# A change to a kernel

A Trainium2 kernel in raw Bass. Each change is traced through the code before it is run; then its result is given, and at the end why.

## The inputs

From the reference program:

~~~python
kernel_name = 'mk_adj_resnorm_d2_adj_r2_55b89d'
~~~

The reference program's inputs, by name, type and shape:

~~~text
x: float32 [8, 1024, 384]
adj: float32 [8, 1024, 1024]
L0_gnn_wq: float32 [384, 384]
L0_gnn_bq: float32 [384]
L0_gnn_wk: float32 [384, 384]
L0_gnn_bk: float32 [384]
L0_gnn_wv: float32 [384, 384]
L0_gnn_bv: float32 [384]
L0_gnn_wo: float32 [384, 384]
L0_gnn_bo: float32 [384]
L0_gnn_w1: float32 [384, 1536]
L0_gnn_b1: float32 [1536]
L0_gnn_w2: float32 [1536, 384]
L0_gnn_b2: float32 [384]
L0_gnn_alpha1: float32 [384]
L0_gnn_gamma1: float32 [384]
L0_gnn_alpha2: float32 [384]
L0_gnn_gamma2: float32 [384]
L1_gnn_Wq: float32 [384, 384]
L1_gnn_bq: float32 [384]
L1_gnn_Wk: float32 [384, 384]
L1_gnn_bk: float32 [384]
L1_gnn_Wv: float32 [384, 384]
L1_gnn_bv: float32 [384]
L1_gnn_beta: float32 []
~~~

## The kernel

This version passes the check below. Parts that the changes do not touch are left out, as marked.

~~~python
from contextlib import ExitStack
import concourse.bass as bass
from concourse import mybir
F32 = mybir.dt.float32
F32R = mybir.dt.float32r
ALU = mybir.AluOpType
ACT = mybir.ActivationFunctionType
P = 128
B, N, D = 8, 1024, 384
FF = 1536
QT = N // P
KT = D // P
CH = 512
NC = N // CH
TPC = CH // P
FT = FF // P
HEADS = (8, 12)
HD = (D // HEADS[0], D // HEADS[1])
GROUP = (2, 4)
VCOL = (64, 32)
RMS_EPS, LN_EPS = 1e-6, 1e-5
MASKED = -9e15
BIG = 3.0e38
STEPS = [QT * h for h in HEADS]
STEP0 = [0, STEPS[0]]
NSTEP = sum(STEPS)
GROUPS = [STEPS[l] // GROUP[l] for l in (0, 1)]
GROUP0 = [0, GROUPS[0]]
NGROUP = sum(GROUPS)
QK = 2 * KT
FIRST_UNITS = [("x", k, 0) for k in range(KT)] + [("qk", u, 0) for u in range(2)]
UNITS = (FIRST_UNITS + [("v", t, 0) for t in range(2)]
# ... lines 33 to 39 left out
PROJ = len(UNITS[0])
SPLIT = PROJ - QT
VLATE = PROJ - TPC
LATE = (4, 3)
PE_LATE = ({-3: (0, 1), -1: (2, 3)}, {-3: (1,), -2: (2, 3)})
DVE_LATE = ({-2: (0, 1), -1: (2,), 0: (3,)}, {-3: (1,), -2: (2, 3)})
NEXT = KT + 2
TR = 2 * NC * KT
HU = NC * FT
LAST = 4
HIDDEN_AHEAD = 3
YS = HU - LAST - 1
ROOTS = 4 * QT
AHEAD = 3
TS = AHEAD + 1
PTS = 8
AS = 2
ADJ_USES = QT // AS
NORM_STEPS = (6, 10, 14)
NORM_LAST = (7, 8, 9)
def done(l, kind, i, c):
    return UNITS[l].index((kind, i, c)) + 1
def splits_through(l, n):
    return sum(kind != "v" for kind, _, _ in UNITS[l % 2][0:n + 1])
def bank_of(l, n):
    if n >= VLATE - 2 * l:
        return (7, 4, 5, 6, 4, 7)[n - VLATE + 2] if l == 1 else (6, 4, 5, 7)[n - VLATE]
    return ((7, 4, 5, 6, 0, 1, 2, 3) if l == 1 else (2, 3, 0, 1, 4, 5, 6, 7))[n % 8]
def last_in_bank(l, n, bank):
    return max((m for m in range(n) if bank_of(l, m) == bank), default=None)
def head_tile(h):
    return h // (P // HD[1])
EXTRA = HEADS[0] - 2
TAIL = 64 - HD[0]
def pair_col(is_k, part, pair):
    return ((2 * is_k + part) * HEADS[0] // 2 + pair) * N
def stack_col(is_k, h):
    return (is_k * HEADS[1] + h) * N
STACK_ROWS = (((0, 0), (1, 32)), ((0, 0), (1, 64)))
SHIFTED_TO = (64, 32)
HELPED = (5, 12)
SHIFTS = {("qk", 3, 1): 0, ("qk", 4, 1): 1, ("qk", 5, 1): 2}
COPIES = ([(u, 1, (0, 1)) for u in range(QK)],
          [(u, 0, (part,)) for part in range(2) for u in range(4)]
          + [(u, 1, (part,)) for u in range(QK) for part in range(2)])
BIASES = 2 * 4 + 2 + 2
def halved(layer, m):
    return layer == 1 and m <= 1
def stack_dmas(layer, m, is_k):
    moves = []
    for c in range(NC if halved(layer, m) else 1):
        if layer == 0:
            for half in range(2):
                for part in range(2):
                    moves.append((64 * half + HD[0], TAIL, part, pair_col(is_k, part, HEADS[0] // 2 - 1),
                                  64 * half + TAIL * m, c))
        else:
            for j in range(P // HD[1]):
                for part, row in STACK_ROWS[is_k]:
                    moves.append((j * HD[1], HD[1], part, stack_col(is_k, m * (P // HD[1]) + j), row, c))
    a, b = HELPED
    return [move + (int((i + 1) * a // b > i * a // b and not (halved(layer, m) and move[-1] == 0)),)
            for i, move in enumerate(moves)]
def stack_sem(layer, m, is_k):
    if (layer, m) == (1, 1):
        return 3 + is_k
    return 2 if (layer, m, is_k) == (1, KT - 1, 1) else is_k
def staged(layer, m, s, queue):
    tiles = [(l, i) for l in range(layer + 1) for i in range(KT if l < layer else m + 1)]
    return 16 * sum(d[-1] == queue for l, i in tiles for w in range(2) if stack_sem(l, i, w) == s
                    for d in stack_dmas(l, i, w))
def gnn_kernel(nc, x, adj, wq0, bq0, wk0, bk0, wv0, bv0, wo, bo, w1, b1, w2, b2, al1, ga1, al2, ga2,
               wq1, bq1, wk1, bk1, wv1, bv1, beta, out):
    with ExitStack() as ctx:
        def sb(name, shape, dt=F32, at=ctx):
            return at.enter_context(nc.sbuf_tensor(name, shape, dt))
        def sem(name):
            return ctx.enter_context(nc.semaphore(name))
        def dram(name, shape):
            return nc.dram_tensor(name, shape, F32, kind="Internal").ap()
        d_qk = dram("split_qk", [2, KT, 2, P, 2 * KT * P])
        d_v = dram("split_v", [2, P, 2 * KT * D])
        d_o = dram("split_o", [P, 2 * KT * D])
        d_ff = dram("split_ff", [FT, P, 2 * 2 * KT * P])
        X = sb("X", [P, QT, D])
        O = sb("O", [P, QT, D])
        V = sb("V", [P, QT, D])
        bvb = sb("bvb", [P, 2, D])
        rowsc = sb("rowsc", [P, 6, D])
        bo_b, b2_b, al1_b, ga1_b, al2_b, ga2_b = (rowsc[:, i, :] for i in range(6))
        small = sb("small", [P, 4 * KT + FT + 4])
        bqk = small[:, 0:4 * KT].rearrange("p (l w m) -> p l w m", l=2, w=2)
# ... lines 132 to 136 left out
        OT = sb("OT", [P, 2, P])
        stat = sb("stat", [P, QT, 13])
        first = ExitStack()
        sb("below_R0", [P, 16 * N], at=first)
        R0 = sb("R0", [P, KT * D], at=first)
        sb("below_T0", [P, 4 * N - KT * D], at=first)
        T0 = sb("T0", [P, TS, N], at=first)
        first.close()
        arena = sb("arena", [P, 24 * N], F32R)
# ... lines 146 to 152 left out
        PT = sb("PT", [P, PTS, QT, P], at=attn)
        T = sb("T", [P, TS, N], at=attn)
        sb("below_wqk", [P, P + P], at=attn)
        maskt = sb("maskt", [P, N], at=attn)
        A = sb("A", [P, AS, N], at=attn)
        attn.close()
        ffn = ExitStack()
        hT = sb("hT", [P, LAST, 2, CH], F32R, ffn)
        xT1 = sb("xT1", [P, NC, 2, KT, CH], F32R, ffn)
        sb("below_wos", [P, 2 * KT * D], at=ffn)
        wos = sb("wos", [P, 2, KT, D], F32R, ffn)
        ffn.close()
        hs = V[:, 0:KT, :].rearrange("p k n -> p (k n)")[:, 0:2 * CH].rearrange("p (i n) -> p i n", i=2)
        sq = V[:, KT, :]
        ps = ctx.enter_context(nc.psum_tensor("ps", [P, 8, CH], F32))
        def f32(ap):
            return ap.bitcast(F32)
        raw = [r_.rearrange("p k n -> p (k n)") for r_ in (V[:, 0:KT, :], V[:, KT:2 * KT, :], O[:, 0:KT, :])]
        consts_in = sem("consts_in")
        bias_in = sem("bias_in")
        ident_zero = sem("ident_zero")
        consts_ready = sem("consts_ready")
        pconst_ready = sem("pconst_ready")
        raw_in = [sem(f"raw_in{i}") for i in range(3)]
        w_scaled = sem("w_scaled")
        w_hi = sem("w_hi")
        w_lo = sem("w_lo")
        split_out = sem("split_out")
        bvb_in = sem("bvb_in")
        later_in = sem("later_in")
        later_step = sem("later_step")
        later_out = sem("later_out")
        x_in = [sem(f"x_in{t}") for t in range(QT)]
        wqk_in = [sem(f"wqk_in{i}") for i in range(4)]
        wv_in = sem("wv_in")
        proj_ready = sem("proj_ready")
        proj_hi = sem("proj_hi")
        proj_done = sem("proj_done")
        stacked = [[sem(f"stacked_{w}_{e}") for w in ("q", "k", "last", "mid_q", "mid_k")] for e in ("sync", "gpsimd")]
        shifted = [sem("shifted_q"), sem("shifted_k")]
        adj_in = [sem(f"adj_in{i}") for i in range(AS)]
        mask_step = sem("mask_step")
        mask_ready = sem("mask_ready")
        scores_ready = sem("scores_ready")
        sum_ready = sem("sum_ready")
        exp_ready = sem("exp_ready")
        pt_ready = sem("pt_ready")
        pt_evacA = sem("pt_evacA")
        pt_evacB = [sem("pt_evacB_vector"), sem("pt_evacB_scalar")]
        pv_ready = sem("pv_ready")
        ot_evac = sem("ot_evac")
        ob_half = sem("ob_half")
        ob_ready = sem("ob_ready")
        recip_ready = sem("recip_ready")
        norm_done = sem("norm_done")
        wo_in = sem("wo_in")
        ff_in = [sem(f"ff_in{f}") for f in range(FT)]
        tr_ready = sem("tr_ready")
        tr_hi = sem("tr_hi")
        tr_lo = sem("tr_lo")
        ao_ready = sem("ao_ready")
        xbo_ready = sem("xbo_ready")
# ... lines 215 to 237 left out
        def rows(w):
            return w.rearrange("(k p) n -> p k n", p=P)
        PIECES = []
        for l, (wq_, wk_, wv_) in enumerate(((wq0, wk0, wv0), (wq1, wk1, wv1))):
            order = "cols" if l else "pairs"
            PIECES.append((rows(wq_), float(HD[l]) ** -0.5, [d_qk[l, m, 0] for m in range(KT)], order))
# ... lines 244 to 247 left out
        for i in range(FT // KT):
            fs = range(i * KT, (i + 1) * KT)
            PIECES.append((rows(w1)[:, :, i * D:(i + 1) * D], None, [d_ff[f][:, 0:half] for f in fs], "cols"))
            PIECES.append((rows(w2)[:, i * KT:(i + 1) * KT, :], None, [d_ff[f][:, half:2 * half] for f in fs], "tiles"))
        PW = 2 * KT * D
        EARLY = 3
        LATER = [6, *range(7, len(PIECES)), 3, 4, 5]
        IN_START = 2
        def split_at():
            return arena[:, 16 * N + KT * D:16 * N + KT * D + PW]
        def third_unit(i):
            return arena[:, 20 * N + i * 2 * KT * P:20 * N + (i + 1) * 2 * KT * P]
        def raw_at(i):
            return raw[i] if i < EARLY else R0[:]
        def split_view(i, part):
            s = split_at()
            kind = PIECES[i][3]
            if kind == "cols":
                return s.rearrange("p (m h k c) -> p h k m c", m=KT, h=2, k=KT)[:, part]
            if kind == "rows":
                return s.rearrange("p (h k n) -> p h k n", h=2, k=KT)[:, part]
            return s.rearrange("p (f h n) -> p h f n", f=KT, h=2)[:, part]
        def raw_view(i):
            v = raw_at(i)
            if PIECES[i][3] == "cols":
                return v.rearrange("p (k m c) -> p k m c", k=KT, m=KT)
            return v.rearrange("p (k n) -> p k n", k=KT)
        def split_parts(i, part):
# ... lines 276 to 281 left out
            for a in range(2):
                pair = heads[:, :, 0:EXTRA * HD[0]].rearrange("p k (m a c) -> p a k m c", a=2, c=HD[0])[:, a]
                tail = heads[:, :, (EXTRA + a) * HD[0]:(EXTRA + a + 1) * HD[0]].rearrange("p k (m c) -> p k m c", c=TAIL)
                for src, at in ((pair, slice(64 * a, 64 * a + HD[0])), (tail, slice(64 * a + HD[0], 64 * (a + 1)))):
                    out_.append((units[:, :, :, at], src[:, :, 0:2, :]))
                    out_.append((third[:, :, at], src[:, :, 2, :]))
            return out_
        def piece_outs(i):
            return len(PIECES[i][2])
        EARLY_OUT = 16 * sum(piece_outs(i) for i in range(EARLY))
        def later_out_through(k):
            return 16 * sum(piece_outs(i) for i in LATER[0:k + 1])
        def stack(is_k, h):
            c = stack_col(is_k, h)
            return arena[0:96, c:c + N]
        def half_rows(is_k, part, h):
            r, c = 64 * (h % 2), pair_col(is_k, part, h // 2)
            return arena[r:r + HD[0], c:c + N]
        def v_cols(layer, h):
            return slice(h * HD[layer], (h + 1) * HD[layer])
        def last_of_group(layer, s):
            return s < STEPS[layer] and s % GROUP[layer] == GROUP[layer] - 1
        def wait_alone(eng, sem_, value):
            eng.wait_ge(sem_, value)
            eng.sem_inc(waits_passed, 1)
        def unit_weights(sp, l, u):
            sp.dma_start(f32(wqk[:, u % 4, :]), d_qk[l, u // 2, u % 2]).then_inc(wqk_in[u % 4], 16)
        def first_weights(sp, l, units):
            for u in units:
                if u < 2:
                    unit_weights(sp, l, u)
            sp.dma_start(f32(wv[:]).rearrange("p h k n -> p (h k n)"), d_v[l]).then_inc(wv_in, 16)
            for u in units:
                if u >= 2:
                    unit_weights(sp, l, u)
        def store_and_next(sp, b, t):
            sp.wait_ge(x_free, b * QT + t + 1)
            nb = (b + 1) % B
            sp.dma_start(X[:, t, :], x[nb, t * P:(t + 1) * P, :]).then_inc(x_in[t], 16)
            sp.wait_ge(out_ready, b * QT + t + 1)
            sp.dma_start(out[b, t * P:(t + 1) * P, :], O[:, t, :]).then_inc(out_done[t], 16)
        def copy_stacks(eng, b, l, u, chunk, parts, mine):
            m, is_k = u // 2, u % 2
            cols = slice(chunk * CH, (chunk + 1) * CH) if halved(l, m) else slice(0, N)
            n = done(l, "qk", u, chunk)
            if l == 1 and m == KT - 1 and parts == (0,):
                for queue in range(2):
                    wait_alone(eng, stacked[queue][3 + is_k], b * staged(1, KT - 1, 3 + is_k, queue) + staged(1, 1, 3 + is_k, queue))
                wait_alone(eng, shifted[is_k], b * KT + 2)
            if parts == (0,):
                wait_alone(eng, proj_hi, b * 2 * SPLIT + l * SPLIT + splits_through(l, n - 1))
            else:
                wait_alone(eng, proj_done, b * 2 * PROJ + l * PROJ + n)
            for row, n, part, col, at, c, queue in stack_dmas(l, m, is_k):
                if queue == mine and part in parts and (c == chunk or not halved(l, m)):
                    eng.dma_start(f32(arena[at:at + n, col + cols.start:col + cols.stop]),
                                  f32(staging(l, u, part)[row:row + n, cols])
                                  ).then_inc(stacked[queue][stack_sem(l, m, is_k)], 16)
        def shift_unit(copy, u):
            is_k, at = u % 2, SHIFTED_TO[u % 2]
            for j in range(P // HD[1]):
                col = stack_col(is_k, u // 2 * (P // HD[1]) + j)
                mm = copy(arena[at:at + HD[1], col:col + N], f32(staging(1, u, 0)[j * HD[1]:(j + 1) * HD[1], :]))
            mm.then_inc(shifted[is_k], 1)
        def wait_stacks(eng, b, l, m, is_k):
            s_ = stack_sem(l, m, is_k)
            for s in (is_k, 2) if s_ == 2 else (s_,):
                for queue in range(2):
                    eng.wait_ge(stacked[queue][s], b * staged(1, KT - 1, s, queue) + staged(l, m, s, queue))
        def o_space(i):
            return O[:].rearrange("p t n -> p (t n)")[:, i * N:(i + 1) * N]
        def staging(l, u, part):
            if l != 1:
                return arena[:, pair_col(u % 2, part, u // 2):pair_col(u % 2, part, u // 2) + N]
            if u // 2 == 1:
                c = stack_col(u % 2, HEADS[1] - 2 + part)
                return arena[:, c:c + N]
            if u != QK - 1:
                return stg[:, u % 2, part, :]
            return o_space(2 * part).bitcast(F32R)
        def adj_rows(l, t):
            return o_space(1) if l == 1 and t == 0 else A[:, (t + 1 - l) % AS, :]
        def t_slot(l, s):
            if l == 0:
                return T0[:, s % TS, :]
            return PT[:, 2 + s, :, :].rearrange("p k q -> p (k q)") if s < 2 else T[:, s % TS, :]
        def pt_slot(i):
            return (i + PTS // 2) % PTS
        def acts_b(l, i):
            return i % 4 == 1 if l == 1 else i % 2 == 1
        def scores_at(l, i):
            ahead = ((3,), (3, 4), (), (3,))[i % 4] if l == 1 else (AHEAD,)
            return [i + a for a in ahead if i + a < STEPS[l]]
        def exps_at(l, i):
            ahead = ((2,), (2, 3), (), (2,))[i % 4] if l == 1 and i >= 0 else (2,)
            return [i + a for a in ahead if i + a < STEPS[l]]
        def products_at(l, i):
            g = (i - l) // GROUP[l] - 1
            return g if (i - l) % GROUP[l] == 0 and 0 <= g < GROUPS[l] else None
        def t_bank(i, part):
            return 4 + (2 * i + part) % 3
        def pt_half(l, i, part):
            dst, src = PT[:, pt_slot(i), :, :], ps[:, t_bank(i, part), :]
            if l == 0:
                return dst[:, :, part * 64:part * 64 + 64], src.rearrange("p (k q) -> p k q", k=QT)
            return dst[:, part * 4:part * 4 + 4, :], src.rearrange("p (k q) -> p k q", k=4)
        def evacs_b(l, i, by):
            return sum(acts_b(l, j) == by for j in range(i))
        def wait_evac_b(eng, b, l, i, by):
            count = sum(evacs_b(l_, STEPS[l_], by) for l_ in (0, 1))
            eng.wait_ge(pt_evacB[by], b * count + l * evacs_b(0, STEPS[0], by) + evacs_b(l, i, by))
        def copied_at(l, i):
            G = GROUP[l]
            return i // G - 1 if G < i < STEPS[l] + G and i % G == G - 1 else None
        def scaled_at(l, i):
            return copied_at(l, i - l)
        def rms(link, b, idx, t, gain):
            nc.vector.wait_ge(rms_ready, b * 2 * QT + idx + 1)
            link(nc.vector.scalar_tensor_tensor(out=O[:, t, :], in0=O[:, t, :], scalar=stat[:, t, 2:3], in1=gain,
                                                op0=ALU.mult, op1=ALU.mult))
        def row_stats(src, t):
            nc.vector.bn_stats(stat[:, t, 4:10], src).then_inc(stats_step, 1)
        def row_variance(b, idx, t):
            wait_alone(nc.vector, stats_step, b * 2 * QT + idx + 1)
            nc.vector.bn_aggr(stat[:, t, 10:12], stat[:, t, 4:10]).then_inc(var_ready, 1)
        def norms_at(i):
            tiles = [(t, NORM_LAST if t == QT - 1 else NORM_STEPS) for t in range(QT)]
            return [(t, part) for t, after in tiles for part in range(3) if i == (t + 1) * HEADS[1] - 1 + after[part]]
        def layer_norm(b, src, dst, idx, t):
            nc.vector.wait_ge(ln_ready, b * 2 * QT + idx + 1)
            return nc.vector.tensor_scalar(dst, src, stat[:, t, 10:11], stat[:, t, 12:13], ALU.subtract, ALU.mult)
        def inverse_root(pool, b, n, src, eps, dst):
            nc.gpsimd.tensor_tensor(src, src, eps, ALU.add).then_inc(root_step, 1)
            pool.wait_ge(root_step, b * ROOTS + n)
            return nc.gpsimd.tensor_tensor(dst, src, powc, ALU.pow)
        def lo_tr(dve, b, k):
            c, kt = k % (NC * KT) // KT, k % KT
            dve.wait_ge(tr_hi, b * TR + k + 1)
            dve.tensor_tensor(xT1[:, c, 1, kt, :], ps[:, tr_bank(k), :], f32(xT1[:, c, 0, kt, :]), ALU.subtract
                              ).then_inc(tr_lo, 1)
        def tail_sum(dve, b, t):
            dve.wait_ge(pre2_ready, b * QT + t + 1)
            dve.wait_ge(y_rows, b * QT + t + 1)
            dve.tensor_tensor(O[:, t, :], ps[:, t % TPC, 0:D], O[:, t, :], ALU.add).then_inc(res_ready, 1)
        def tail_norms(dve, b, link, t):
            rms(link, b, QT + t, t, al2_b)
            dve.wait_ge(pool_step, b * QT + t + 1)
            link(dve.tensor_tensor(O[:, t, :], O[:, t, :], X[:, t, :], ALU.add))
            row_stats(O[:, t, :], t)
            row_variance(b, t, t)
        def tail_end(dve, b, t):
            layer_norm(b, O[:, t, :], X[:, t, :], t, t).then_inc(x_ready, 1)
        def lo_unit(dve, b, l, n):
            kind, i, c = UNITS[l % 2][n]
            src, sl = ps[:, bank_of(l, n), :], slice(c * CH, (c + 1) * CH)
            if kind == "v":
                dve.wait_ge(proj_ready, b * 2 * PROJ + l * PROJ + n + 1)
                dve.tensor_tensor(V[:, i, :], src[:, 0:D], bvb[:, l, :], ALU.add).then_inc(proj_done, 1)
                return
            splits = splits_through(l, n)
            dve.wait_ge(proj_hi, b * 2 * SPLIT + l * SPLIT + splits)
            if kind == "x":
                dve.tensor_tensor(xT[:, 1, i, sl], src, f32(xT[:, 0, i, sl]), ALU.subtract).then_inc(proj_done, 1)
            else:
                m, is_k = i // 2, i % 2
                if (l, i, c) == (1, QK - 1, 0):
                    dve.wait_ge(mask_ready, b * QT + 1)
                dve.scalar_tensor_tensor(
                    out=staging(l, i, 1)[:, sl], in0=src, scalar=bqk[:, l % 2, is_k, m:m + 1],
                    in1=f32(staging(l, i, 0)[:, sl]), op0=ALU.add, op1=ALU.subtract).then_inc(proj_done, 1)
        def feed_forward(b, link):
            dve = nc.vector
# ... lines 454 to 456 left out
            def x1(t):
                rms(link, b, t, t, al1_b)
                dve.tensor_tensor(O[:, t, :], O[:, t, :], ga1_b, ALU.add).then_inc(x1_ready, 1)
# ... lines 460 to 493 left out
        def tr_bank(k):
            if k < NC * KT:
                return k
            return (7, 0, 1)[k % KT] if k < NC * KT + KT else 7
        def ao_bank(t):
            return (6 + t) % 8
        def transposed_unit(pe, k):
            c, kt = k % (NC * KT) // KT, k % KT
            for j in range(TPC):
                mm = pe.transpose(ps[:, tr_bank(k), j * P:(j + 1) * P], O[:, c * TPC + j, kt * P:(kt + 1) * P], ident[:])
            mm.then_inc(tr_ready, 1)
        block = ctx.enter_context(nc.Block())
        @block.sync
        def _(sp):
            for i in range(EARLY):
                sp.dma_start(raw[i].rearrange("p (k n) -> p k n", k=KT), PIECES[i][0]).then_inc(raw_in[i], 16)
            for t in range(QT):
                sp.dma_start(X[:, t, :], x[0, t * P:(t + 1) * P, :]).then_inc(x_in[t], 16)
            for i in range(EARLY):
                sp.wait_ge(w_lo, i + 1)
                if i == 2:
                    sp.dma_start(d_v[0], f32(wv[:]).rearrange("p h k n -> p (h k n)")).then_inc(split_out, 16)
                else:
                    for m in range(KT):
                        src = wqk[:, 2 * m + i, :] if m < 2 else third_unit(i)
                        sp.dma_start(d_qk[0, m, i], f32(src)).then_inc(split_out, 16)
            with nc.Fori(0, B, engines=[sp.engine], hint_back_edge=True) as b:
                for l in (0, 1):
                    if l == 1:
                        wait_alone(sp, later_out, later_out_through(len(LATER) - 1))
                        sp.wait_ge(ao_ready, b * QT + QT)
                        for u in range(4):
                            unit_weights(sp, l, u)
                        sp.dma_start(f32(wv[:]).rearrange("p h k n -> p (h k n)"), d_v[l]).then_inc(wv_in, 16)
                    for u, c, parts in COPIES[l]:
                        copy_stacks(sp, b, l, u, c, parts, 0)
                        if l == 1 and (u, c, parts) == (3, 0, (0,)):
                            sp.wait_ge(x_ready, b * QT + QT)
                            sp.dma_start(adj_rows(l, 0), adj[b, 0:P, :]).then_inc(adj_in[0], 16)
                        if u + 4 < QK and c == 1 and 1 in parts:
                            if l == 0:
                                wait_alone(sp, split_out, EARLY_OUT)
                            sp.wait_ge(proj_ready, b * 2 * PROJ + l * PROJ + done(l, "qk", u, 1))
                            unit_weights(sp, l, u + 4)
                        if u == 3 and c == NC - 1 and 1 in parts:
                            sp.dma_start(adj_rows(l, l), adj[b, l * P:(l + 1) * P, :]).then_inc(adj_in[l], 16)
                    for t in range(1 + l, QT):
                        if t >= AS:
                            sp.wait_ge(sum_ready, b * NSTEP + STEP0[l] + (t - AS + 1) * HEADS[l])
                        sp.dma_start(adj_rows(l, t), adj[b, t * P:(t + 1) * P, :]).then_inc(adj_in[t % AS], 16)
                        if l == 1 and t >= 3:
                            store_and_next(sp, b, t - 3)
                    if l == 0:
                        wait_alone(sp, later_out, later_out_through(0))
                        sp.wait_ge(sum_ready, b * NSTEP + STEPS[0])
                        sp.dma_start(f32(wos[:]).rearrange("p h k n -> p (h k n)"), d_o).then_inc(wo_in, 16)
                        wait_alone(sp, later_out, later_out_through(len(LATER) - 1))
                        sp.wait_ge(scores_ready, b * NSTEP + STEPS[0])
                        for f in range(FT):
# ... lines 553 to 570 left out
            for t in range(QT):
                sp.wait_ge(x_in[t], 16 * (B + 1))
        @block.gpsimd
        def _(pool):
            nc.gpsimd.memset(ident[:], 0.0).then_inc(ident_zero, 1)
            pool.wait_ge(ident_zero, 1)
            nc.gpsimd.affine_select(out=ident[:], in_=ident[:], compare_op=ALU.not_equal, fill=1.0, base=0,
                                    pattern=[[-1, P]], channel_multiplier=1).then_inc(consts_ready, 1)
            nc.gpsimd.memset(powc, -0.5).then_inc(pconst_ready, 1)
            nc.gpsimd.memset(epsr, RMS_EPS).then_inc(pconst_ready, 1)
            nc.gpsimd.memset(epsl, LN_EPS).then_inc(pconst_ready, 1)
            for w, r in enumerate((bq0, bk0)):
                for a in range(2):
                    pool.dma_start(bqk[64 * a:64 * a + HD[0], 0, w, :],
                                   r[0:EXTRA * HD[0]].rearrange("(m a p) -> a p m", a=2, p=HD[0])[a],
                                   allow_slow_non_contiguous=True).then_inc(bias_in, 16)
                    pool.dma_start(bqk[64 * a + HD[0]:64 * (a + 1), 0, w, :],
                                   r[(EXTRA + a) * HD[0]:(EXTRA + a + 1) * HD[0]].rearrange("(m p) -> p m", p=TAIL),
                                   allow_slow_non_contiguous=True).then_inc(bias_in, 16)
            for w, r in enumerate((bq1, bk1)):
                pool.dma_start(bqk[:, 1, w, :], r.rearrange("(m p) -> p m", p=P),
                               allow_slow_non_contiguous=True).then_inc(bias_in, 16)
            pool.dma_start(b1c, b1.rearrange("(m p) -> p m", p=P), allow_slow_non_contiguous=True).then_inc(bias_in, 16)
            pool.dma_start(betac, beta.partition_broadcast(P)).then_inc(bias_in, 16)
            pool.wait_ge(x_in[TPC - 1], 16)
            for i, r in enumerate((bv0, bv1)):
                pool.dma_start(bvb[:, i, :], r.partition_broadcast(P)).then_inc(bvb_in, 16)
            steps = [0]
            def step(ins):
                steps[0] += 1
                ins.then_inc(later_step, 1)
                wait_alone(pool, later_step, steps[0])
            def fetch(k):
                pool.dma_start(R0[:].rearrange("p (k n) -> p k n", k=KT), PIECES[LATER[k]][0]).then_inc(later_in, 16)
            def split_later(k):
                i = LATER[k]
                wait_alone(pool, later_in, 16 * (k + 1))
                if PIECES[i][1] is not None:
                    step(nc.gpsimd.tensor_scalar(R0[:], R0[:], PIECES[i][1], None, ALU.mult))
                if k > 0:
                    wait_alone(pool, later_out, later_out_through(k - 1))
                (hi, src), = split_parts(i, 0)
                (lo, _), = split_parts(i, 1)
                step(nc.gpsimd.tensor_copy(hi, src))
                step(nc.gpsimd.tensor_tensor(lo, src, f32(hi), ALU.subtract))
                if k + 1 < len(LATER):
                    fetch(k + 1)
                parts = split_at().rearrange("p (d n) -> p d n", d=piece_outs(i))
                for d, dst in enumerate(PIECES[i][2]):
                    pool.dma_start(dst, f32(parts[:, d, :])).then_inc(later_out, 16)
            fetch(0)
            for i, r in enumerate((bo, b2, al1, ga1, al2, ga2)):
                pool.dma_start(rowsc[:, i, :], r.partition_broadcast(P)).then_inc(consts_in, 16)
            for k in range(IN_START):
                split_later(k)
            pool.wait_ge(consts_in, 16 * 6)
            pool.wait_ge(bias_in, 16 * BIASES)
            nc.gpsimd.tensor_tensor(ga2_b, ga2_b, bo_b, ALU.subtract).then_inc(pconst_ready, 1)
            pool.wait_ge(pconst_ready, 4)
            pool.wait_ge(split_out, EARLY_OUT)
            def one_pass(b, first):
                for u, c, parts in COPIES[0]:
                    copy_stacks(pool, b, 0, u, c, parts, 1)
                for t in range(QT):
                    nc.gpsimd.tensor_tensor(X[:, t, :], X[:, t, :], bo_b, ALU.add).then_inc(xbo_ready, 1)
                if first:
                    for k in range(IN_START, len(LATER)):
                        split_later(k)
                for t in range(QT):
                    pool.wait_ge(sq_ready, b * 2 * QT + t + 1)
                    inverse_root(pool, b, t + 1, stat[:, t, 0:1], epsr, stat[:, t, 2:3]).then_inc(rms_ready, 1)
                pool.wait_ge(h_lo, b * HU + 3)
                for t in range(QT):
                    nc.gpsimd.tensor_tensor(X[:, t, :], X[:, t, :], ga2_b, ALU.add).then_inc(pool_step, 1)
                for t in range(QT):
                    pool.wait_ge(tr_ready, b * TR + NC * KT + (t // TPC + 1) * KT)
                    nc.gpsimd.tensor_tensor(O[:, t, :], O[:, t, :], b2_b, ALU.add).then_inc(pre2_ready, 1)
                n = QT
                for c in range(NC):
                    for t in range(c * TPC, (c + 1) * TPC):
                        n += 1
                        pool.wait_ge(sq_ready, b * 2 * QT + QT + t + 1)
                        inverse_root(pool, b, n, stat[:, t, 0:1], epsr, stat[:, t, 2:3]).then_inc(rms_ready, 1)
                    for t in range(c * TPC, (c + 1) * TPC):
                        n += 1
                        pool.wait_ge(var_ready, b * 2 * QT + t + 1)
                        inverse_root(pool, b, n, stat[:, t, 11:12], epsl, stat[:, t, 12:13]).then_inc(ln_ready, 1)
                def mask(t):
                    rows_, m = adj_rows(1, t), maskt[:]
                    if t == 1:
                        pool.wait_ge(proj_ready, b * 2 * PROJ + PROJ + done(1, "qk", QK - 1, 1))
                    pool.wait_ge(mask_ready, b * QT + t)
                    wait_alone(pool, adj_in[t % AS], b * 32 * ADJ_USES + 16 * (ADJ_USES + t // AS + 1))
                    nc.gpsimd.tensor_scalar(m, rows_, 0.0, MASKED, ALU.is_le, ALU.mult).then_inc(mask_step, 1)
                    wait_alone(pool, mask_step, b * 2 * (QT - 1) + 2 * t - 1)
                    nc.gpsimd.tensor_scalar(rows_, rows_, betac[:, 0:1], None, ALU.mult).then_inc(mask_step, 1)
                    pool.wait_ge(mask_step, b * 2 * (QT - 1) + 2 * t)
                    nc.gpsimd.tensor_tensor(rows_, rows_, m, ALU.add).then_inc(mask_ready, 1)
                for u, c, parts in COPIES[1]:
                    copy_stacks(pool, b, 1, u, c, parts, 1)
                for t in range(1, QT + 2):
                    if t < QT:
                        mask(t)
                    if t >= 2:
                        pool.wait_ge(norm_done, b * NGROUP + GROUP0[1] + (t - 1) * (HEADS[1] // GROUP[1]))
                        nc.gpsimd.tensor_tensor(O[:, t - 2, :], O[:, t - 2, :], X[:, t - 2, :], ALU.add).then_inc(x_free, 1)
                        pool.wait_ge(var_ready, b * 2 * QT + QT + t - 1)
                        inverse_root(pool, b, 3 * QT + t - 1, stat[:, t - 2, 11:12], epsl,
                                     stat[:, t - 2, 12:13]).then_inc(ln_ready, 1)
            one_pass(0, True)
            with nc.Fori(1, B, engines=[pool.engine], hint_back_edge=True) as b:
                one_pass(b, False)
        @block.scalar
        def _(act):
            scaled = 0
            for i in range(EARLY):
                act.wait_ge(raw_in[i], 16)
                if PIECES[i][1] is not None:
                    nc.scalar.mul(raw[i], raw[i], PIECES[i][1]).then_inc(w_scaled, 1)
                    scaled += 1
                    act.wait_ge(w_scaled, scaled)
# ... lines 692 to 698 left out
            def hi_unit(b, l, n):
                kind, i, c = UNITS[l % 2][n]
                if kind == "v":
                    return
                act.wait_ge(proj_ready, b * 2 * PROJ + l * PROJ + n + 1)
                src, sl = ps[:, bank_of(l, n), :], slice(c * CH, (c + 1) * CH)
                if kind == "x":
                    nc.scalar.copy(xT[:, 0, i, sl], src).then_inc(proj_hi, 1)
                else:
# ... lines 708 to 713 left out
                    if l == 1 and UNITS[1][n] in SHIFTS:
                        sm = SHIFTS[UNITS[1][n]]
                        act.wait_ge(proj_hi, b * 2 * SPLIT + l * SPLIT + splits_through(l, done(1, "qk", 2 * sm, 1) - 1))
                        if sm == KT - 1:
                            wait_stacks(act, b, l, 1, 0)
# ... lines 719 to 722 left out
            def hi_tr(b, k):
                act.wait_ge(tr_ready, b * TR + k + 1)
                nc.scalar.copy(xT1[:, k % (NC * KT) // KT, 0, k % KT, :], ps[:, tr_bank(k), :]).then_inc(tr_hi, 1)
            with nc.Fori(0, B, engines=[act.engine], hint_back_edge=True) as b:
                for l in (0, 1):
                    for n in range(KT if l else NEXT, PROJ):
                        hi_unit(b, l, n)
                    n = STEPS[l]
                    for i in range(-2, n + GROUP[l] + 2):
                        g = copied_at(l, i)
                        if g is not None:
                            act.wait_ge(pv_ready, b * NGROUP + GROUP0[l] + g + 1)
                            if g >= 2:
# ... lines 736 to 762 left out
                        def square(idx, t):
                            act.wait_ge(res_ready, b * 2 * QT + idx + 1)
                            if idx >= 1:
                                act.wait_ge(sq_ready, b * 2 * QT + idx)
                            nc.scalar.activation(sq, O[:, t, :], ACT.Square, scale=float(D) ** -0.5,
                                                 accum_out=stat[:, t, 0:1]).then_inc(sq_ready, 1)
# ... lines 769 to 797 left out
        def _(dve):
# ... lines 799 to 809 left out
            LINKS = QT * 3 + 1
            with nc.Fori(0, B, engines=[dve.engine], hint_back_edge=True) as b:
                chain = [0]
                def link(ins):
                    chain[0] += 1
                    ins.then_inc(dve_step, 1)
                    dve.wait_ge(dve_step, b * LINKS + chain[0])
                for l in (0, 1):
                    for n in range(KT if l else NEXT, PROJ - LATE[l]):
                        lo_unit(dve, b, l, n)
                        if l == 1 and UNITS[1][n] in SHIFTS:
                            sm = SHIFTS[UNITS[1][n]]
                            dve.wait_ge(proj_hi, b * 2 * SPLIT + l * SPLIT + splits_through(l, done(1, "qk", 2 * sm + 1, 1) - 1))
                            if sm == KT - 1:
                                wait_stacks(dve, b, 1, 1, 1)
                                dve.wait_ge(shifted[1], b * KT + 2)
                            shift_unit(dve.tensor_copy, 2 * sm + 1)
                        if l == 1 and n == PROJ - QT:
                            dve.wait_ge(adj_in[0], b * 32 * ADJ_USES + 16 * (ADJ_USES + 1))
                            link(dve.tensor_scalar(o_space(2), adj_rows(1, 0), 0.0, MASKED, ALU.is_le, ALU.mult))
# ... lines 830 to 833 left out
                    for i in range(-AHEAD, n + 1 + max(G, NORM_LAST[-1])):
                        g = scaled_at(l, i)
                        if g is not None:
                            t, h0 = g * G // HEADS[l], g * G % HEADS[l]
                            dve.wait_ge(recip_ready, b * NGROUP + GROUP0[l] + g + 1)
# ... lines 839 to 860 left out
                        for v in DVE_LATE[l].get(i, ()):
                            lo_unit(dve, b, l, VLATE + v)
                        if 0 <= i < n and not acts_b(l, i):
                            dve.wait_ge(pt_ready, b * 2 * NSTEP + 2 * (STEP0[l] + i) + 2)
                            if i >= PTS:
# ... lines 866 to 870 left out
                        if i == n:
                            for k in range(KT):
                                if l == 0:
                                    lo_tr(dve, b, k)
                                else:
                                    lo_unit(dve, b, 2, k)
                        last = i - 1 - l
                        if last >= 0 and last_of_group(l, last):
                            g = last // G
                            t, h0 = g * G // HEADS[l], g * G % HEADS[l]
                            dve.wait_ge(exp_ready, b * NSTEP + STEP0[l] + last + 1)
                            nc.vector.reciprocal(rsum[:, t, h0:h0 + G], rsum[:, t, h0:h0 + G]).then_inc(recip_ready, 1)
                        if l == 1 and i in (n + 3, n + 5):
# ... lines 884 to 897 left out
        def _(pe):
            pe.wait_ge(consts_ready, 1)
            def split_product(dst, a_hi, a_lo, b_hi, b_lo, first, last):
                pe.matmul(dst, a_hi, b_hi, start=first, stop=False)
                pe.matmul(dst, a_hi, b_lo, start=False, stop=False)
                return pe.matmul(dst, a_lo, b_hi, start=False, stop=last)
            def project(b, l, n):
                kind, i, c = UNITS[l % 2][n]
                at = bank_of(l, n)
                bank = ps[:, at, :]
                before = last_in_bank(l, n, at)
                if before is not None:
                    pe.wait_ge(proj_done, b * 2 * PROJ + l * PROJ + before + 1)
                elif l == 1:
                    if 1 <= n <= 3:
                        pe.wait_ge(h_hi, b * HU + HU - 3 + n)
                    elif at < 4:
                        pe.wait_ge(res_ready, b * 2 * QT + QT + TPC + at + 1)
                if kind == "x":
                    for j in range(TPC):
# ... lines 918 to 924 left out
                elif kind == "qk":
# ... lines 926 to 928 left out
                    if i == 0:
                        pe.wait_ge(proj_done, b * 2 * PROJ + l * PROJ + done(l % 2, "x", KT - 1, c))
                    w = wqk[:, i % 4, :].rearrange("p (h k c) -> p h k c", h=2, k=KT)
                    sl = slice(c * CH, (c + 1) * CH)
# ... lines 933 to 957 left out
            def pair_scores(b, s, c):
                t, h = s // HEADS[0], s % HEADS[0]
                if c == 0:
                    if s >= 2:
                        pe.wait_ge(sum_ready, b * NSTEP + s)
                    if t == 0 and h < EXTRA:
                        pe.wait_ge(proj_done, b * 2 * PROJ + done(0, "qk", h + 1, 1))
                    elif t == 0:
                        for q in range(2):
                            wait_stacks(pe, b, 0, KT - 1, q)
                sl = slice(c * CH, (c + 1) * CH)
                for p, (qp, kp) in enumerate(((0, 0), (1, 0), (0, 1))):
                    for j in range(2):
                        mm = pe.matmul(ps[:, 2 * j + c, :], half_rows(0, qp, h + j)[:, t * P:(t + 1) * P],
# ... lines 972 to 974 left out
            def turn_rows(b, g, j):
                at = slice(64 * j, 64 * j + 64)
                if j == 0:
                    wait_alone(pe, ot_evac, b * NGROUP + g + 1)
                else:
                    wait_alone(pe, ob_half, b * GROUPS[0] + g + 1)
                pe.transpose(ps[:, 7, at], OT[at, g % 2, :], ident[at, at]).then_inc((ob_half, ob_ready)[j], 1)
            def turn_step(b, i):
                for part in range(2):
                    if 2 * i + part < 3:
                        pe.wait_ge(proj_done, b * 2 * PROJ + 1 + last_in_bank(0, PROJ, t_bank(i, part)))
                if i >= 2:
                    wait_evac_b(pe, b, 0, i - 1, acts_b(0, i - 2))
# ... lines 988 to 990 left out
                for k in range(QT):
                    for j in range(2):
                        at = slice(64 * j, 64 * j + 64)
                        mm = pe.transpose(ps[:, t_bank(i, j), k * 64:(k + 1) * 64],
                                          t_slot(0, i)[at, k * P:(k + 1) * P], ident[at, at])
                        if k == QT - 1:
                            mm.then_inc(pt_ready, 1)
            for n in range(NEXT):
                project(0, 0, n)
            with nc.Fori(0, B, engines=[pe.engine], hint_back_edge=True) as b:
                for l in (0, 1):
                    for n in range(KT if l else NEXT, PROJ - LATE[l]):
                        project(b, l, n)
                    n, G, vc = STEPS[l], GROUP[l], VCOL[l]
                    pe.wait_ge(proj_done, b * 2 * PROJ + l * PROJ + 1 + max(last_in_bank(l, VLATE, a) for a in range(4)))
                    for i in range(-AHEAD, n + G + 2):
                        s = i + AHEAD
# ... lines 1008 to 1017 left out
                        if l == 1 and 0 <= i < n:
                            pe.wait_ge(exp_ready, b * NSTEP + STEP0[l] + i + 1)
                            for part in range(2):
                                if 2 * i + part < 3:
                                    pe.wait_ge(proj_done, b * 2 * PROJ + l * PROJ + 1 + last_in_bank(l, PROJ, t_bank(i, part)))
                                if part == 0 and i >= 2:
                                    wait_evac_b(pe, b, l, i - 1, acts_b(l, i - 2))
# ... lines 1025 to 1034 left out
                        if l == 0 and i >= 0:
                            for c in range(NC):
                                if g is not None:
                                    turn_rows(b, g, c)
                                if s < n and s % 2 == 0:
                                    pair_scores(b, s, c)
                        elif g is not None:
                            pe.wait_ge(ot_evac, b * NGROUP + GROUP0[l] + g + 1)
                            pe.transpose(ps[:, 7, 0:P], OT[:, g % 2, :], ident[:]).then_inc(ob_ready, 1)
# ... lines 1044 to 1054 left out
                        g = products_at(l, i)
                        if g is not None:
                            pe.wait_ge(pt_evacA, b * NSTEP + STEP0[l] + (g + 1) * G)
                            for by in range(2):
# ... lines 1059 to 1061 left out
                            else:
                                pe.wait_ge(proj_done, b * 2 * PROJ + (l + 1) * PROJ)
                            for k in range(QT):
                                for j in range(G):
# ... lines 1066 to 1070 left out
                    def last_banks_read():
                        pe.wait_ge(norm_done, b * NGROUP + GROUP0[l] + GROUPS[l])
                    if l == 1:
                        last_banks_read()
                    if l == 0:
# ... lines 1076 to 1093 left out
                        def hidden(k):
# ... lines 1095 to 1107 left out
                            mm.then_inc(h_ready, 1)
                        def result(k, tiles):
                            c, f = k // FT, k % FT
                            w = arena[:, f * 2 * half + half:(f + 1) * 2 * half].rearrange("p (h n) -> p h n", h=2)
                            for j in tiles:
                                if c > 0 and f == 0:
                                    pe.wait_ge(res_ready, b * 2 * QT + QT + (c - 1) * TPC + j + 1)
                                sl = slice(j * P, (j + 1) * P)
                                mm = split_product(ps[:, j, 0:D], hT[:, k % LAST, 0, sl], hT[:, k % LAST, 1, sl],
                                                   w[:, 0, :], w[:, 1, :], f == 0, f == FT - 1)
                                if f == FT - 1:
                                    mm.then_inc(y_rows, 1)
                            return mm
# ... lines 1121 to 1143 left out
_INS = ['x', 'adj'] + ['L0_gnn_' + n for n in _L0] + ['L1_gnn_' + n for n in _L1]
def kernel(**inputs):
# ... lines 1146 to 1151 left out
    for name in _INS:
# ... lines 1153 to 1156 left out
        args.append(nc.dram_tensor(f"in_{name}", a.shape, _mybir.dt.from_np(a.dtype), kind="ExternalInput").ap())
    o = nc.dram_tensor("out_0", (B, N, D), _mybir.dt.float32, kind="ExternalOutput").ap()
# ... lines 1159 to 1162 left out
~~~

## The check

Each version is built for the chip and then run in the instruction-level simulator with its race detector on. The run must end, and the outputs must be finite and agree with the reference within bounds. A version can fail by a data race, a semaphore race, a deadlock, NaN or inf, wrong values, a read of memory that it has not written, or a refusal by the build. The simulator fills memory that was never written with NaN and refuses most reads of bytes that still belong to an earlier tile.

## Change 1, to the kernel above

~~~diff
--- before.py
+++ after.py
@@ -77,7 +77,6 @@
     return (is_k * HEADS[1] + h) * N
 STACK_ROWS = (((0, 0), (1, 32)), ((0, 0), (1, 64)))
 SHIFTED_TO = (64, 32)
-HELPED = (5, 12)
 SHIFTS = {("qk", 3, 1): 0, ("qk", 4, 1): 1, ("qk", 5, 1): 2}
 COPIES = ([(u, 1, (0, 1)) for u in range(QK)],
           [(u, 0, (part,)) for part in range(2) for u in range(4)]
@@ -97,17 +96,14 @@
             for j in range(P // HD[1]):
                 for part, row in STACK_ROWS[is_k]:
                     moves.append((j * HD[1], HD[1], part, stack_col(is_k, m * (P // HD[1]) + j), row, c))
-    a, b = HELPED
-    return [move + (int((i + 1) * a // b > i * a // b and not (halved(layer, m) and move[-1] == 0)),)
-            for i, move in enumerate(moves)]
+    return moves
 def stack_sem(layer, m, is_k):
     if (layer, m) == (1, 1):
         return 3 + is_k
     return 2 if (layer, m, is_k) == (1, KT - 1, 1) else is_k
-def staged(layer, m, s, queue):
+def staged(layer, m, s):
     tiles = [(l, i) for l in range(layer + 1) for i in range(KT if l < layer else m + 1)]
-    return 16 * sum(d[-1] == queue for l, i in tiles for w in range(2) if stack_sem(l, i, w) == s
-                    for d in stack_dmas(l, i, w))
+    return 16 * sum(len(stack_dmas(l, i, w)) for l, i in tiles for w in range(2) if stack_sem(l, i, w) == s)
 def gnn_kernel(nc, x, adj, wq0, bq0, wk0, bk0, wv0, bv0, wo, bo, w1, b1, w2, b2, al1, ga1, al2, ga2,
                wq1, bq1, wk1, bk1, wv1, bv1, beta, out):
     with ExitStack() as ctx:
@@ -188,7 +184,7 @@
         proj_ready = sem("proj_ready")
         proj_hi = sem("proj_hi")
         proj_done = sem("proj_done")
-        stacked = [[sem(f"stacked_{w}_{e}") for w in ("q", "k", "last", "mid_q", "mid_k")] for e in ("sync", "gpsimd")]
+        stacked = [sem(f"stacked_{w}") for w in ("q", "k", "last", "mid_q", "mid_k")]
         shifted = [sem("shifted_q"), sem("shifted_k")]
         adj_in = [sem(f"adj_in{i}") for i in range(AS)]
         mask_step = sem("mask_step")
@@ -320,23 +316,22 @@
             sp.dma_start(X[:, t, :], x[nb, t * P:(t + 1) * P, :]).then_inc(x_in[t], 16)
             sp.wait_ge(out_ready, b * QT + t + 1)
             sp.dma_start(out[b, t * P:(t + 1) * P, :], O[:, t, :]).then_inc(out_done[t], 16)
-        def copy_stacks(eng, b, l, u, chunk, parts, mine):
+        def copy_stacks(eng, b, l, u, chunk, parts):
             m, is_k = u // 2, u % 2
             cols = slice(chunk * CH, (chunk + 1) * CH) if halved(l, m) else slice(0, N)
             n = done(l, "qk", u, chunk)
             if l == 1 and m == KT - 1 and parts == (0,):
-                for queue in range(2):
-                    wait_alone(eng, stacked[queue][3 + is_k], b * staged(1, KT - 1, 3 + is_k, queue) + staged(1, 1, 3 + is_k, queue))
+                wait_alone(eng, stacked[3 + is_k], b * staged(1, KT - 1, 3 + is_k) + staged(1, 1, 3 + is_k))
                 wait_alone(eng, shifted[is_k], b * KT + 2)
             if parts == (0,):
                 wait_alone(eng, proj_hi, b * 2 * SPLIT + l * SPLIT + splits_through(l, n - 1))
             else:
                 wait_alone(eng, proj_done, b * 2 * PROJ + l * PROJ + n)
-            for row, n, part, col, at, c, queue in stack_dmas(l, m, is_k):
-                if queue == mine and part in parts and (c == chunk or not halved(l, m)):
+            for row, n, part, col, at, c in stack_dmas(l, m, is_k):
+                if part in parts and (c == chunk or not halved(l, m)):
                     eng.dma_start(f32(arena[at:at + n, col + cols.start:col + cols.stop]),
                                   f32(staging(l, u, part)[row:row + n, cols])
-                                  ).then_inc(stacked[queue][stack_sem(l, m, is_k)], 16)
+                                  ).then_inc(stacked[stack_sem(l, m, is_k)], 16)
         def shift_unit(copy, u):
             is_k, at = u % 2, SHIFTED_TO[u % 2]
             for j in range(P // HD[1]):
@@ -346,8 +341,7 @@
         def wait_stacks(eng, b, l, m, is_k):
             s_ = stack_sem(l, m, is_k)
             for s in (is_k, 2) if s_ == 2 else (s_,):
-                for queue in range(2):
-                    eng.wait_ge(stacked[queue][s], b * staged(1, KT - 1, s, queue) + staged(l, m, s, queue))
+                eng.wait_ge(stacked[s], b * staged(1, KT - 1, s) + staged(l, m, s))
         def o_space(i):
             return O[:].rearrange("p t n -> p (t n)")[:, i * N:(i + 1) * N]
         def staging(l, u, part):
@@ -526,7 +520,7 @@
                             unit_weights(sp, l, u)
                         sp.dma_start(f32(wv[:]).rearrange("p h k n -> p (h k n)"), d_v[l]).then_inc(wv_in, 16)
                     for u, c, parts in COPIES[l]:
-                        copy_stacks(sp, b, l, u, c, parts, 0)
+                        copy_stacks(sp, b, l, u, c, parts)
                         if l == 1 and (u, c, parts) == (3, 0, (0,)):
                             sp.wait_ge(x_ready, b * QT + QT)
                             sp.dma_start(adj_rows(l, 0), adj[b, 0:P, :]).then_inc(adj_in[0], 16)
@@ -629,8 +623,7 @@
             pool.wait_ge(pconst_ready, 4)
             pool.wait_ge(split_out, EARLY_OUT)
             def one_pass(b, first):
-                for u, c, parts in COPIES[0]:
-                    copy_stacks(pool, b, 0, u, c, parts, 1)
+                wait_alone(pool, proj_done, b * 2 * PROJ + done(0, "x", KT - 1, 1))
                 for t in range(QT):
                     nc.gpsimd.tensor_tensor(X[:, t, :], X[:, t, :], bo_b, ALU.add).then_inc(xbo_ready, 1)
                 if first:
@@ -666,8 +659,6 @@
                     nc.gpsimd.tensor_scalar(rows_, rows_, betac[:, 0:1], None, ALU.mult).then_inc(mask_step, 1)
                     pool.wait_ge(mask_step, b * 2 * (QT - 1) + 2 * t)
                     nc.gpsimd.tensor_tensor(rows_, rows_, m, ALU.add).then_inc(mask_ready, 1)
-                for u, c, parts in COPIES[1]:
-                    copy_stacks(pool, b, 1, u, c, parts, 1)
                 for t in range(1, QT + 2):
                     if t < QT:
                         mask(t)
~~~

### Trace

1. Hunks in order.
   - `HELPED` goes, and `stack_dmas` returns six-field tuples without a queue.
   - `staged(layer, m, s)` counts all DMAs of a semaphore.
   - `stacked` becomes five semaphores instead of two sets of five.
   - `copy_stacks` loses `mine` and issues every move; its waits use the single semaphores.
   - `wait_stacks` waits once per semaphore.
   - The sync call loses its `0`.
   - Pool's layer 0 copy loop becomes `wait_alone(pool, proj_done, b * 2 * PROJ + done(0, "x", KT - 1, 1))`.
   - Pool's layer 1 copy loop goes, with all its waits.

2. Does each move get issued exactly once? Sync walks all of `COPIES[l]`. Layer 0 has (u, 1, (0, 1)) for six units, not halved, four moves each. In layer 1, m = 0 and 1 are halved: 4 j × 2 parts × 2 chunks = 16 moves per unit. Entries (u, 0, part) for u 0..3 issue c = 0 and entries (u, 1, part) issue c = 1. For m = 2, `c` is 0 while chunk is 1, but `not halved` lets all 8 through, split by part. Every move is met once. The tuple unpacks six names from six fields, the last being `c`.

3. Do the counts agree? `stacked[0]` per batch takes 3 × 4 from layer 0, 16 from (1,0,q) and 8 from (1,2,q): 36 DMAs, 576. `staged(1, KT-1, 0)` gives 16 × 36 = 576. `stacked[1]` takes 12 + 16 = 28, or 448, and `stacked[2]` takes 8, or 128. `stacked[3]` and `[4]` take 16 DMAs, 256 each, and `staged(1, 1, 3)` is also 256. For b = 1 the layer 0 wait is 576 + 192 = 768, which is what twelve further DMAs give. The last batch works the same way. All targets are reachable and are multiples of 16 over whole DMAs.

4. Can sync now block on itself? Its new work is only DMA issues; every wait in `copy_stacks` was already executed by sync, since the old queue test stood inside the inner loop. For u = 4, part 0, the wait is `stacked[3]` at b·256 + 256. The moves of u = 2 are the entries (2,0,(0,)), (2,0,(1,)), (2,1,(0,)) and (2,1,(1,)), all earlier in `COPIES[1]`. For u = 5 the same holds for u = 3. No self-wait arises, and `shifted` ≥ b·3 + 2 comes from other engines as before.

5. Can heads 10 and 11 be overwritten while still being read as staging? `staging(1, 2 or 3, part)` is the stack column of heads 10 and 11, which the m = 2 moves write. The Trainium skill's DMA page says two DMAs through one engine are not ordered and a completion wait is needed. That wait is present: `wait_alone(eng, stacked[3 + is_k], ...)` at the full count, before part 0; part 1 follows on the same engine.

6. Can a merged semaphore be met by the wrong increments? The same DMA page warns about DMAs in flight sharing a semaphore. Layer 0 waits ask for all twelve DMAs of the layer. For them to be mixed with (1,0), layer 1 units would have to be projected before pe passed `wait_stacks(pe, b, 0, KT - 1, q)`, which precedes the layer 0 scores. On `stacked[0]`, (1,2,q) follows (1,0,q). `staging(1, 4, .)` is `stg[:, 0]`, the same bytes as u = 0, so writing it requires the m = 0 copies to be complete; the line for that falls in `hi_unit`, whose deciding lines are left out. The merge adds no new kind of sharing there: the old sync set also held both tiles (five of the eight moves for m = 2). (1,1) and (1,2,k) have semaphores of their own. One issuing queue per semaphore remains true.

7. Is `X += bo_b` now too early? It formerly followed every qk unit; now it follows the last x unit. Before it, X must be loaded and read by the transposes. The "x" `lo_unit` waits `proj_hi`, which follows `proj_ready` from pe, and pe transposed X. Only dve increments `proj_done`, in unit order, so value b·2·PROJ + done covers all x units up to (x, 2, 1). `project` itself uses `done(l % 2, "x", KT - 1, c)` to mean that all of xT's chunk is complete, so the unit exists and is the last of its chunk. Qk projections read xT, not X. The wait also covers the X load of batch b + 1, whose transposes come after `x_in`. `bo_b` is covered by `pool.wait_ge(consts_in, 16 * 6)`.

8. Does `split_later` in the first pass now collide with layer 0 projection? R0 lies over arena 16N..16N+1152, and `split_at` spans 16N+1152 to 16N+3456, below 20N. Layer 0 pair columns end at 16N (largest index 15). `third_unit` at 20N and T0 from 20N are clear of both. The wait on `split_out` at `EARLY_OUT` still stands before `one_pass`. Destinations d_ff and layer 1 weights are loaded by sync only after `later_out` waits. Reuse of R0 and `split_at` remains chained by `later_step` and `later_out`. Running earlier is harmless.

9. Does `mask(1)` lose protection? It writes `maskt` and A[1]. Together maskt and A take N + 2N = 3072 columns, and the pad before them is named `below_wqk`; four wqk slots of 768 are also 3072. maskt covers slot 0 and part of slot 1, used by u = 4 and 5. The retained `pool.wait_ge(proj_ready, ... done(1, "qk", QK - 1, 1))` closes that. A[1] covers part of slot 2 and slot 3; its DMA is issued by sync after the `proj_ready` wait for unit (3, 1) in the same iteration, and pool waits `adj_in[1]` at 16·5 in batch 0: four from layer 0, one from layer 1. `mask_ready` at b·QT + 1 comes from the t = 0 mask.

10. Did pool's removed waits protect its later O writes? O[:, 0, :] overlaps `o_space(0)`, the staging of u = 5. At t = 2 pool waits `norm_done` for three groups, i.e. heads 0 to 11 of tile 0. Those include heads 8 to 11, whose operands include the u = 5 stacks; `head_scores` is left out, so its wait cannot be quoted. Sync's copies of u = 5 feed that same data dependency as before. Pool's old copy waits concerned only projection and issue, not completion of the u = 5 reads, so nothing is lost.

11. The added operands are plain DMAs SBUF to SBUF from sync, same dtype through `f32`, same shapes; no cast needs the gpsimd queue. Buffers do not grow.

12. No fault was found. The riskiest new access is pool's earlier `X[:, t, :] + bo_b`, closed by the `proj_done` wait on the last x unit; next is the earlier mask, closed by the kept `proj_ready` wait. The version is expected to pass, with some doubt left by unprinted lines.

Verdict before the run: it passes the check (chance of passing: 94 in 100).

### Result

The version passed the check. It also gave the right result on a Trainium2 chip.

## Why change 1 passed

A near version failed with a data race:

~~~text
RaceCondition: Single-core race (core 0)
WRITE(X) without proper synchronization with prior op READ(X) which is PE instruction #1, but this WRITE is only synchronized with PE instructions through #0.
Prior Instruction I-6826 :  PE Matmult wait:S[x_in0]>=16 out=[dt.float32@ps_set+1024:[[4096, 128], [1, 128]]] in=[dt.float32@ident_set:[[128, 128], [1, 128]], dt.float32@X_set:[[3072, 128], [1, 128]]] start_tensor_calc=True stop_tensor_calc=True is_transpose=True tile_size=(128, 128) tile_position=(0, 0) 
[cut]
~~~

From that version to this one:

~~~diff
--- before.py
+++ after.py
@@ -624,4 +624,5 @@
             pool.wait_ge(split_out, EARLY_OUT)
             def one_pass(b, first):
+                wait_alone(pool, proj_done, b * 2 * PROJ + done(0, "x", KT - 1, 1))
                 for t in range(QT):
                     nc.gpsimd.tensor_tensor(X[:, t, :], X[:, t, :], bo_b, ALU.add).then_inc(xbo_ready, 1)
~~~

The place most likely to break is Pool's `X[:, t, :] + bo_b`. The removed loop `for u, c, parts in COPIES[0]` copied stacks and, through `copy_stacks`, also waited on `proj_done` for every layer 0 qk unit. That held the in-place update of X behind PE's transposes of X.

The change keeps an order with `wait_alone(pool, proj_done, b * 2 * PROJ + done(0, "x", KT - 1, 1))`. For an x unit, `lo_unit` waits `proj_hi`; `hi_unit` raises that after `proj_ready`. Reaching the count therefore means that the x units through `("x", KT - 1, 1)` have been transposed, so X may change. Later qk units read the split transposes, not X.

The near version differs by that one line. Its run reports `WRITE(X)` unordered with `READ(X)` by PE instruction #1, the transpose I-6826 with `S[x_in0]>=16`; the writer is ordered only through PE #0. The printed part of the message does not name the writing instruction; the line that differs stands before Pool's adds, and the first of them, at t = 0, writes the tile that this transpose reads. The rule, from the code and the message: an in-place write needs a wait that follows every earlier read by another engine.

The merged `stacked` counts also hold: `staged` and the issues both give 576, 448, 128, 256 and 256 per batch.

The trace in hindsight. The forecast was right, and step 7 decided it. Step 9 is false in "issued by sync after the `proj_ready` wait for unit (3, 1)": that wait sits under `u + 4 < QK`, and 7 < 6 fails. The order comes from `copy_stacks` at (3, 1, (1,)), which waits `proj_done` for `done(1, "qk", 3, 1)`; the conclusion stands. Step 6 is false in "which precedes the layer 0 scores": in `pair_scores` the waits on the stacks are met only at t = 0 and h = 6, after the scores of heads 0 to 5 of that tile, and the wait still comes before any layer 1 projection. Step 10 is false in "concerned only projection and issue": the removed layer 1 loop also waited, for m = KT - 1, on `stacked[queue][3 + is_k]` and `shifted[is_k]`, but none of these waits covers the reads of u = 5.

The recounted DMA totals agree, as does the split of five and three under `HELPED`. Step 6 rests on left-out lines of `hi_unit`, step 10 on `head_scores`, and step 9's overlay on unprinted placements. The simulator pass settles these doubts for the checker; for the chip, the run there gave the right result.

To carry over. When copies move off a queue, list the waits inside the removed loop, and check that each later in-place write on that queue still waits for a count that follows the last read of its buffer.
